# A change to a kernel

A Trainium2 kernel in raw Bass. Each change is traced through the code before it is run; then its result is given, and at the end why.

## The inputs

From the reference program:

~~~python
kernel_name = 'mk_xattn_ffn_d4_seqx_r8_a59b2f'
~~~

The reference program's inputs, by name, type and shape:

~~~text
x: float32 [32, 128, 128]
ctx_1024: float32 [32, 128, 128]
L0_xattn_Wg: float32 [128, 8]
L0_xattn_bg: float32 [8]
L0_xattn_W1: float32 [8, 128, 512]
L0_xattn_b1: float32 [8, 512]
L0_xattn_W2: float32 [8, 512, 128]
L0_xattn_b2: float32 [8, 128]
L0_ffn_centroids: float32 [8, 128]
L0_ffn_routing_bias: float32 [8]
L0_ffn_Wfc_r: float32 [8, 512, 128]
L0_ffn_Wproj_r: float32 [8, 128, 512]
L0_ffn_Wfc_sh: float32 [2, 512, 128]
L0_ffn_Wproj_sh: float32 [2, 128, 512]
L1_xattn_Wq: float32 [128, 128]
L1_xattn_bq: float32 [128]
L1_xattn_Wk: float32 [128, 128]
L1_xattn_bk: float32 [128]
L1_xattn_Wv: float32 [128, 128]
L1_xattn_bv: float32 [128]
L1_xattn_Wo: float32 [128, 128]
L1_xattn_bo: float32 [128]
L1_ffn_gate_w: float32 [8, 128]
L1_ffn_fc1_w: float32 [8, 512, 128]
L1_ffn_fc1_b: float32 [8, 1, 512]
L1_ffn_fc2_w: float32 [8, 512, 128]
L1_ffn_fc2_b: float32 [8, 1, 128]
L2_xattn_w_concat: float32 [128, 128]
L2_ffn_weight: float32 [128, 128]
L2_ffn_bias: float32 [128]
L3_xattn_Wq: float32 [16, 128, 8]
L3_xattn_Wk: float32 [16, 128, 8]
L3_xattn_Wv: float32 [16, 128, 8]
L3_xattn_Wo: float32 [128, 128]
L3_ffn_router_w: float32 [32, 128]
L3_ffn_router_bias: float32 [32]
L3_ffn_gate_w: float32 [32, 128, 128]
L3_ffn_up_w: float32 [32, 128, 128]
L3_ffn_down_w: float32 [32, 128, 128]
L3_ffn_sgate_w: float32 [512, 128]
L3_ffn_sup_w: float32 [512, 128]
L3_ffn_sdown_w: float32 [128, 512]
~~~

## The kernel

This version passes the check below. Parts that the changes do not touch are left out, as marked.

~~~python
from contextlib import ExitStack
import numpy as np
import concourse.bass as bass
from concourse import mybir
F32 = mybir.dt.float32
F32R = mybir.dt.float32r
BF16 = mybir.dt.bfloat16
F16 = mybir.dt.float16
FP8 = mybir.dt.float8e4
U32 = mybir.dt.uint32
I32 = mybir.dt.int32
ALU = mybir.AluOpType
ACT = mybir.ActivationFunctionType
AX = mybir.AxisListType
D = 128
TILES = 32
N = TILES * D
CH = 512
CHUNKS = N // CH
# ... lines 20 to 24 left out
HEADS = 16
HD = D // HEADS
PIECES = 3
GROUPS = HEADS // 4
# ... lines 29 to 36 left out
        self.sem, self.base, self.per, self.slots = sem, base, per, slots
        self.credit = per * slots
    def done(self, i):
        return i * self.per + (self.base + self.per * (1 + self.slots))
# ... lines 41 to 44 left out
        self.sem, self.count = sem, 0
# ... lines 46 to 64 left out
        sem, base = self.counters[name]
# ... lines 66 to 193 left out
def norm_phase(k, name, routed=0, add_xn=False, router=None, rows=False, columns=True):
    nc = k.nc
    SLOTS = 4
    with ExitStack() as here:
# ... lines 198 to 201 left out
        ring = None if rows else k.sb(f"{name}_xn", [128, 4, TPC, D], F32, here)
# ... lines 203 to 227 left out
        def normal(c, t):
            if rows:
                return k.rows[:, c * TPC + t, :D]
            return ring[:, c % 4, t]
# ... lines 232 to 244 left out
        def _(act):
# ... lines 246 to 269 left out
            def weigh(c):
                act.wait_ge(brought[c % SLOTS].sem, brought[c % SLOTS].done(c // SLOTS))
                for t in range(TPC):
                    i, row = c * TPC + t, got[:, c % SLOTS, t, D:]
                    done = act.activation(row, row, ACT.Copy, scale=k.gates[:, 1, i:i + 1])
# ... lines 275 to 390 left out
def send_rows(k, pool, first, end, sem):
    for m in range(first, end):
# ... lines 393 to 395 left out
def route_phase(k, name, E, top, logits, rule, blocks, size=CH, bias=None, cap=None):
    nc = k.nc
    W = TILES * E
    L = TILES * (top if cap else 1)
# ... lines 400 to 402 left out
    with ExitStack() as here:
# ... lines 404 to 412 left out
        before = k.sb(f"{name}_before", [128, 128], BF16, here)
# ... lines 414 to 417 left out
        row = k.sb(f"{name}_row", [128, E * L], F32, here)
# ... lines 419 to 519 left out
        def _(dve):
# ... lines 521 to 590 left out
            for b in range(banks):
# ... lines 592 to 595 left out
                link(dve, dve.tensor_tensor(row[:, part], cum[:, part], ps_all[b][:, :n], ALU.subtract))
                link(dve, dve.tensor_tensor(row[:, part], row[:, part], ps_in[b][:, :n], ALU.add))
            by_e = row[:].rearrange("p (e l) -> p e l", l=L)
# ... lines 599 to 613 left out
            if cap is not None:
                valid = cum[:].rearrange("p (e j t) -> p j t e", j=top, t=TILES)
                link(dve, dve.tensor_scalar(cum[:], row[:], float(cap), None, ALU.is_lt))
            link(dve, dve.tensor_tensor(by_e, by_e, spread(first_row[:], L), ALU.add))
            for j in range(top):
                if cap is not None:
                    mine = row[:].rearrange("p (e j t) -> p j t e", j=top, t=TILES)[:, j]
                    link(dve, dve.tensor_tensor(v3(eq[:]), v3(picks[:, j]), valid[:, j], ALU.mult))
                    link(dve, dve.tensor_reduce(ok[:, j], v3(eq[:]), AX.X, ALU.add))
                else:
                    mine = row[:].rearrange("p (e t) -> p t e", t=TILES)
# ... lines 625 to 657 left out
def moe_phase(k, name, kind, E, top, blocks, w_dram, bias=None, shared=0, fixed=0, blank_last=False):
# ... lines 659 to 670 left out
    ROWS_IN = 6
    OUT = 4
    with ExitStack() as here:
# ... lines 674 to 684 left out
        if shared:
# ... lines 686 to 694 left out
            first = k.counter("first_product", 2 * steps)
# ... lines 696 to 775 left out
        def _(pe):
            def shared_up(t):
# ... lines 778 to 780 left out
                for p in range(2):
# ... lines 782 to 785 left out
                    last.then_inc(first.sem, 1)
# ... lines 787 to 805 left out
            if shared:
                for s in (first, second, zturned):
# ... lines 808 to 858 left out
        def _(act):
            def shared_curve(t):
                for p in range(2):
                    act.wait_ge(first.sem, first.done(2 * t + p))
                    act.wait_ge(hsplit.sem, hsplit.free(2 * t + p))
                    act.wait_ge(second.sem, second.free(t))
                    for dst in (hf[:, p], hh[:, t % 2, p * HB:p * HB + HB]):
                        for f in range(2):
                            half = slice(f * CH, f * CH + CH)
                            last = act.activation(dst[:, half], psu[p][:, half], func)
# ... lines 869 to 892 left out
        def _(dve):
# ... lines 894 to 928 left out
            def place(b):
                row = xr[:, b % ROWS_IN]
# ... lines 931 to 934 left out
                link(dve, dve.scalar_tensor_tensor(home[:], row[:, :, D + 4], k.expert_at[:, b:b + 1], row[:, :, D],
# ... lines 936 to 956 left out
def gated_phase(k, name, E, top, w_dram, shared, choice, out):
# ... lines 958 to 969 left out
    with ExitStack() as here:
# ... lines 971 to 1003 left out
        first = k.counter("first_product", steps)
# ... lines 1005 to 1028 left out
        def pair_steps(lo, hi, one):
            for s in range(lo - 3, hi):
                for stage, ahead in (("turn", 3), ("first", 2), ("back", 1), ("second", 0)):
# ... lines 1032 to 1086 left out
        def _(pe):
            for s in (first, second, zturned):
                pe.nop().then_inc(s.sem, s.credit)
            def up(t):
# ... lines 1091 to 1098 left out
                done.then_inc(first.sem, 1)
# ... lines 1100 to 1129 left out
            def one(p, stage):
# ... lines 1131 to 1138 left out
                elif stage == "first":
# ... lines 1140 to 1142 left out
                    for u, n in enumerate(tiles):
# ... lines 1144 to 1155 left out
                else:
# ... lines 1157 to 1159 left out
                    for u, n in enumerate(tiles):
# ... lines 1161 to 1190 left out
        def _(act):
# ... lines 1192 to 1195 left out
            def curve(t):
                act.wait_ge(first.sem, first.done(t))
# ... lines 1198 to 1213 left out
            def one(p, stage):
# ... lines 1215 to 1219 left out
                elif stage == "first":
# ... lines 1221 to 1259 left out
        def _(dve):
# ... lines 1261 to 1340 left out
            def one(p, stage):
                if stage == "first":
# ... lines 1343 to 1371 left out
def attention_phase(k, name, kind, w_q=None, w_k=None, w_v=None, w_o=None, b_q=None, b_k=None, b_v=None, b_o=None,
# ... lines 1373 to 1376 left out
    scale = float(np.float32(1.0) / np.float32(np.sqrt(np.float32(HD))))
    BPC = TPC
    BODY = 2 * BPC
    NB = GROUPS if stable else 2
    with ExitStack() as here:
        flat = k.sb(f"{name}_flat", [128, 2, CH], F32R, here) if project else None
        mov = k.sb(f"{name}_mov", [128, 2, CH], F32R, here) if project else None
        stat = k.sb(f"{name}_stat", [128, 2, GROUPS, CH], F32R, here)
        ring = k.sb(f"{name}_ring", [128, 2, GROUPS, 4, 2 * D], F32R, here)
        vx = k.sb(f"{name}_vx", [128, 2, BPC, HEADS * HD], F32, here)
# ... lines 1387 to 1407 left out
        pst = [] if stable else [k.ps(f"{name}_pst{g}", here) for g in range(2)]
        pso = [k.ps(f"{name}_pso{u}", here) for u in range(2)]
        psm = k.ps(f"{name}_psm", here)
        psr = k.ps(f"{name}_psr", here)
        n_loads = 5 if stable else 1
        weights_in = k.counter("projections_in", 3 * project, 16, slots=0)
        loaded = k.counter("loaded", n_loads, 16)
        masked = [k.counter(f"masked{s}", CHUNKS, 16 * 4 * PIECES, slots=1) for s in range(2)]
        stat_in = [k.counter(f"stat_in{u}", CHUNKS // 2, 16 * PIECES, slots=1) for u in range(2)]
        mov_out = k.counter("mov_out", CHUNKS, 16 * (1 if project else 2), slots=1)
        stat_out = k.counter("stat_out", CHUNKS, 16, slots=1)
        v_in = k.counter("v_in", CHUNKS * (not project), 16, slots=1)
        wh_done = k.counter("proj_w_high", int(project))
        wl_done = k.counter("proj_w_low", int(project))
        zeroed = k.counter("zeroed", 4)
        half_zeroed = k.counter("half_zeroed", 1)
        pieces = k.counter("piece_product", 4 * CHUNKS * project, slots=1)
        piece_out = k.counter("piece_taken", 4 * CHUNKS * project, slots=1)
        tmp_high = k.counter("piece_high", 2 * CHUNKS * project, slots=1)
        mov_ready = k.counter("mov_ready", CHUNKS * project, slots=1)
        stat_ready = k.counter("stat_ready", CHUNKS * project)
        v_taken = k.counter("v_taken", CHUNKS * (not project), slots=1)
        score = k.counter("score", GROUPS * TILES, slots=32)
        curve = k.counter("curve", GROUPS * TILES)
        shift = k.counter("shift", (GROUPS - stable) * TILES)
        fronted = k.counter("own_shift", TILES, slots=0) if stable else None
        exped = k.counter("exped", GROUPS * TILES)
        tposed = k.counter("tposed", GROUPS * TILES * (not stable), slots=4)
        probs = k.counter("probs", GROUPS * TILES, slots=NB)
        values = k.counter("values", TILES, slots=8)
        padded = k.counter("padded", 2 * TILES, slots=16)
        octets = k.counter("octets", TILES, slots=1)
        rawtaken = k.counter("rawtaken", TILES)
        rawturned = k.counter("rawturned", TILES)
        inverse = k.counter("inverse", TILES)
        onorm = k.counter("onorm", TILES)
        oturned = k.counter("oturned", TILES)
        otaken = k.counter("otaken", TILES)
        oproj = k.counter("oproj", TILES)
        xadded = k.counter("xadded", TILES, slots=1)
        bo_added = k.counter("bo_added", int(stable))
        block = here.enter_context(nc.Block())
        def sweep(eng, chunk_piece, scores, item, after_first=None, before_scores=None):
            for q in range(4):
                chunk_piece(0, 0, q)
            if before_scores:
                before_scores()
            for g in range(GROUPS):
                scores(0, 0, g)
            if after_first:
                after_first()
            def body(i, first=False, last=False):
                for j in range(BODY):
                    if not (last and j >= BPC):
                        chunk_piece(i, 1 + j // BPC, j % BPC)
                    item(i, j, not (last and j == BODY - 1), not (first and j == 0))
            body(0, first=True)
            with eng.Fori(1, CHUNKS // 2 - 1) as i:
                body(i)
            body(CHUNKS // 2 - 1, last=True)
        def chunk(i, u):
            return i * 2 + u
        def batch(i, j):
            return i * BODY + j
        mov_rows, stat_rows = k.mov_rows, k.stat_rows
        by_head = mov_rows.rearrange("(g r i) c -> r i g c", r=4, i=HD)
        by_group = stat_rows.rearrange("(g x) c -> x g c", x=4 * HD)
        def group(i, j, g):
            return i * (BODY * GROUPS) + (j * GROUPS + g)
        @block.sync
        def _(sp):
            for s in [loaded, v_in, mov_out, stat_out] + stat_in + masked:
                sp.nop().then_inc(s.sem, s.credit)
            if project:
                for n, w in enumerate((w_q, w_k, w_v)):
                    sp.dma_start(wraw[:, n * D:n * D + D], w).then_inc(weights_in.sem, 16)
            if stable:
                for n, b in enumerate((b_q, b_k, b_v)):
# ... lines 1486 to 1492 stand in the diff
                        sp.wait_ge(mov_ready.sem, mov_ready.done(c))
                        sp.sem_inc(k.passed, 1)
                        sp.dma_start(mov_rows[:, cols(c, 2 * CH)], mov[:].rearrange("p s q -> p (s q)").bitcast(F32)) \
                            .then_inc(mov_out.sem, 16)
                        sp.wait_ge(stat_ready.sem, stat_ready.done(c))
                        sp.sem_inc(k.passed, 1)
                        sp.dma_start(stat_rows[:, cols(c, 2 * CH)], flat[:].rearrange("p s q -> p (s q)").bitcast(F32)) \
                            .then_inc(stat_out.sem, 16)
                    else:
                        for part in range(2):
                            sp.dma_start(mov_rows[:, bass.ds(c * (2 * CH) + part * CH, CH)]
                                         .rearrange("p (t q) -> p t q", q=D),
                                         k.context[:, cols(c, TPC), part, :].bitcast(F32)).then_inc(mov_out.sem, 16)
                        sp.dma_start(stat_rows[:, cols(c, 2 * CH)].rearrange("p (s q) -> p s q", s=2),
                                     k.xn[:, :, cols(c)].bitcast(F32)).then_inc(stat_out.sem, 16)
                        sp.wait_ge(v_taken.sem, v_taken.free(c))
                        sp.sem_inc(k.passed, 1)
                        sp.dma_start(vtmp[:], ctx_tok[:, cols(c)]).then_inc(v_in.sem, 16)
                    sp.wait_ge(mov_out.sem, mov_out.done(c))
                    sp.sem_inc(k.passed, 1)
                    for half in range(2):
                        if half == 0:
                            sp.wait_ge(zeroed.sem, zeroed.done(0))
                        else:
# ... lines 1517 to 1523 stand in the diff
                                sp.dma_start(ring[row:row + HD, half, :, h, :].bitcast(F32),
                                             by_head[h][:, :, tok]).then_inc(masked[half].sem, 16)
                        if half == 0:
                            sp.wait_ge(stat_out.sem, stat_out.done(c))
# ... lines 1528 to 1538 stand in the diff
            pool.nop().then_inc(bo_added.sem, bo_added.credit)
            pool.nop().then_inc(padded.sem, padded.credit)
            pool.memset(ring[:, 0].rearrange("p g h q -> p (g h q)").bitcast(F32), 0.0).then_inc(zeroed.sem, 1)
            pool.wait_ge(zeroed.sem, zeroed.done(0))
            pool.memset(stat[4 * HD * PIECES:].rearrange("p s g q -> p (s g q)").bitcast(F32), 0.0) \
                .then_inc(zeroed.sem, 1)
            pool.wait_ge(zeroed.sem, zeroed.done(1))
            def split(i, u, q):
                c, n, m = chunk(i, u), i * 8 + (4 * u + q), i * 4 + (2 * u + q)
                out, ready, free = (mov, mov_ready, mov_out) if q == 0 else (flat, stat_ready, stat_out)
                pool.wait_ge(piece_out.sem, piece_out.done(n))
                pool.sem_inc(k.passed, 1)
                pool.wait_ge(free.sem, free.free(c))
                pool.sem_inc(k.passed, 1)
                pool.tensor_copy(out[:, 0], ptmp).then_inc(tmp_high.sem, 1)
                pool.wait_ge(tmp_high.sem, tmp_high.done(m))
                pool.tensor_tensor(out[:, 1], ptmp, out[:, 0].bitcast(F32), ALU.subtract).then_inc(ready.sem, 1)
            if stable:
                for s in (tmp_high, mov_ready, stat_ready):
                    pool.nop().then_inc(s.sem, s.credit)
                for q in range(2):
                    split(0, 0, q)
                pool.memset(vpad.rearrange("p o h w -> p (o h w)"), 0.0).then_inc(zeroed.sem, 1)
                pool.wait_ge(zeroed.sem, zeroed.done(2))
                pool.memset(vpad[:, :, :, HD:HD + 1], 1.0).then_inc(zeroed.sem, 1)
                pool.wait_ge(zeroed.sem, zeroed.done(3))
                pool.wait_ge(loaded.sem, loaded.done(n_loads - 1))
                pool.tensor_tensor(k.X[:].rearrange("p (t d) -> p t d", d=D),
                                                k.X[:].rearrange("p (t d) -> p t d", d=D),
                                                bo.unsqueeze(1).to_broadcast([128, TILES, D]), ALU.add) \
                                                    .then_inc(bo_added.sem, 1)
            def body(i, last=False):
                for j in range(BODY):
                    u, b = j // BPC, j % BPC
                    if b == 0:
                        if project:
                            pool.wait_ge(piece_out.sem, piece_out.done(i * 8 + (4 * u + 3)))
                        else:
                            pool.wait_ge(v_taken.sem, v_taken.done(chunk(i, u)))
                    for o in range(2):
                        if o == 0:
                            pool.wait_ge(octets.sem, octets.free(i * BODY + j))
                        else:
                            pool.wait_ge(values.sem, values.free(i * BODY + (j + 7)))
                        pool.sem_inc(k.passed, 1)
                        pool.tensor_copy(vpad[:, o, :, 0:HD],
                                                    vx[:, u, b, o * OCT * HD:(o + 1) * OCT * HD]
                                                    .rearrange("p (h d) -> p h d", h=OCT)).then_inc(padded.sem, 1)
                    if stable and b < 2 and not (last and j >= BPC):
                        split(i, 1 + u, b)
            with pool.Fori(0, CHUNKS // 2 - 1) as i:
                body(i)
            body(CHUNKS // 2 - 1, last=True)
        order = (0, 1) if stable else (1, 0)
        @block.tensor
        def _(pe):
            for s in (pieces, score, tposed, octets, values, rawturned, oturned, oproj):
                pe.nop().then_inc(s.sem, s.credit)
            if project:
                pe.wait_ge(wl_done.sem, wl_done.done(0))
            def chunk_piece(i, u, q):
                if not project:
                    return
                c = chunk(i, u)
                n = i * 8 + (4 * u + q)
                pe.wait_ge(piece_out.sem, piece_out.free(n))
                if q == 3:
                    pe.wait_ge(piece_out.sem, piece_out.done(i * 8 + (4 * u + 2)))
                    for t in range(TPC):
                        last = pe.transpose(psm[:, D * t:D * t + D], vtmp[:, D * t:D * t + D], k.ident[:])
                    last.then_inc(pieces.sem, 1)
                    return
                w = order[q] if q < 2 else 2
                w = slice(w * D, w * D + D)
                if q < 2 and order[q] == 0:
                    xh, xl = (k.xn[:, part, cols(c)] for part in range(2))
                else:
                    xh, xl = (k.context[:, cols(c, TPC), part, :] for part in range(2))
                mm3(pe, psm[:], wh[:, w], wl[:, w], xh, xl).then_inc(pieces.sem, 1)
            def scores(i, j, g):
                u, b, half = (j // BPC) % 2, j % BPC, (j // 2) % 2
                if g == 0:
                    pe.wait_ge(stat_in[u].sem, stat_in[u].done(i + j // BODY))
                    pe.wait_ge(masked[half].sem, masked[half].done(i * 2 + j // BPC))
                pe.wait_ge((probs if stable else shift).sem, (probs if stable else shift).free(group(i, j, g)))
                a = slice(b * D, b * D + D)
                pe.matmul(pss[g % NB][:], stat[:, u, g, a], ring[:, half, g, :, D * (b % 2):D * (b % 2) + D],
# ... lines 1626 to 1662 left out
            def item(i, j, more, behind):
                for g in range(GROUPS):
                    if more:
                        scores(i, j + 1, g)
                    if not stable:
                        tpose(i, j, g)
                    if g == 1 and behind:
                        turn_raw(i, j - 1)
                    if g > 0:
                        times_v(i, j, g - 1)
                    if g == 3 and behind:
                        turn(i, j - 1)
                times_v(i, j, GROUPS - 1)
                if behind:
                    out(i, j - 1)
                if not more:
                    turn_raw(i, j)
                    turn(i, j)
                    out(i, j)
            def operands_clear():
                pe.wait_ge(loaded.sem, loaded.done(n_loads - 1))
                pe.wait_ge(zeroed.sem, zeroed.done(3))
                pe.wait_ge(half_zeroed.sem, half_zeroed.done(0))
            sweep(pe, chunk_piece, scores, item, before_scores=operands_clear)
        @block.scalar
        def _(act):
            for s in (exped, rawtaken, otaken) + ((curve,) if stable else (probs,)):
                act.nop().then_inc(s.sem, s.credit)
            if stable:
                nc.scalar.preload_act_table_set("natural_log_exp_and_others")
                act.wait_ge(loaded.sem, loaded.done(n_loads - 1))
            def chunk_piece(i, u, q):
                if q != 2 or not project:
                    return
                n = i * 8 + (4 * u + q)
                act.wait_ge(pieces.sem, pieces.done(n))
                act.wait_ge(piece_out.sem, piece_out.free(n))
                if stable:
                    act.activation(vtmp[:], psm[:], ACT.Identity, bias=bias[:, 2:3]).then_inc(piece_out.sem, 1)
                else:
                    act.activation(vtmp[:], psm[:], ACT.Copy).then_inc(piece_out.sem, 1)
            def scores(i, j, g):
                n = group(i, j, g)
                if stable and g == GROUPS - 1:
                    act.wait_ge(score.sem, score.done(n))
                    act.activation(rot[:, g % 2], pss[g][:], ACT.Relu, scale=-1.0).then_inc(fronted.sem, 1)
                    act.wait_ge(fronted.sem, fronted.done(batch(i, j)))
                elif stable:
                    act.wait_ge(shift.sem, shift.done(i * (BODY * (GROUPS - 1)) + (j * (GROUPS - 1) + g)))
                else:
                    act.wait_ge(shift.sem, shift.done(n))
                if stable:
                    act.wait_ge(probs.sem, probs.free(n))
                    act.activation(expd[:, g], rot[:, g % 2], ACT.Ln, bias=1.0).then_inc(curve.sem, 1)
                    act.wait_ge(curve.sem, curve.done(n))
                    act.activation(expd[:, g], expd[:, g], ACT.Exp, scale=-1.0).then_inc(exped.sem, 1)
                else:
                    act.wait_ge(tposed.sem, tposed.free(n))
                    act.activation(expd[:, g], rot[:, g % 2], ACT.Exp, scale=scale).then_inc(exped.sem, 1)
            def take_raw(i, j):
                act.wait_ge(values.sem, values.done(batch(i, j)))
                act.wait_ge(rawturned.sem, rawturned.free(batch(i, j)))
                act.activation(oraw[:, j % 2], pso[j % 2][:, :2 * D], ACT.Copy).then_inc(rawtaken.sem, 1)
            def take(i, j):
                act.wait_ge(oturned.sem, oturned.done(batch(i, j)))
                act.wait_ge(oproj.sem, oproj.free(batch(i, j)))
                act.activation(ot[:, j % 2], psr[:, :D], ACT.Copy).then_inc(otaken.sem, 1)
            def item(i, j, more, behind):
                for g in range(GROUPS):
                    if g == 0 and behind:
                        take_raw(i, j - 1)
                    if not stable:
                        act.wait_ge(tposed.sem, tposed.done(group(i, j, g)))
                        act.wait_ge(values.sem, values.free(i * BODY + (j + 6)))
                        act.activation(prob[:, j % 2, g], pst[g % 2][:], ACT.Copy).then_inc(probs.sem, 1)
                    if g == 3 and behind:
                        take(i, j - 1)
                    if more:
                        scores(i, j + 1, g)
# ... lines 1742 to 1748 stand in the diff
                    ((probs,) if stable else (curve, tmp_high, mov_ready, stat_ready)):
                dve.nop().then_inc(s.sem, s.credit)
            dve.nop().then_inc(half_zeroed.sem, half_zeroed.credit)
            if project:
                dve.wait_ge(weights_in.sem, weights_in.done(2))
                dve.tensor_copy(wh[:], wraw).then_inc(wh_done.sem, 1)
                dve.wait_ge(wh_done.sem, wh_done.done(0))
                dve.tensor_tensor(wl[:], wraw, wh[:].bitcast(F32), ALU.subtract).then_inc(wl_done.sem, 1)
                dve.wait_ge(wl_done.sem, wl_done.done(0))
            dve.wait_ge(loaded.sem, loaded.done(n_loads - 1))
            def clear_half():
                dve.memset(ring[:, 1].rearrange("p g h q -> p (g h q)").bitcast(F32), 0.0).then_inc(half_zeroed.sem, 1)
            def chunk_piece(i, u, q):
                c = chunk(i, u)
                n = i * 8 + (4 * u + q)
                if q == 2:
                    return
                if q == 3:
                    dve.wait_ge(padded.sem, padded.free(i * (4 * BPC) + (2 * u * BPC + 7)))
                    if project:
                        dve.wait_ge(pieces.sem, pieces.done(n))
                        src = psm[:]
                    else:
                        dve.wait_ge(v_in.sem, v_in.done(c))
                        src = vtmp[:]
                    ins = dve.tensor_copy(vx[:, u % 2], src.rearrange("p (b d) -> p b d", b=BPC))
                    ins.then_inc((piece_out if project else v_taken).sem, 1)
                    return
                if not project:
                    return
                dve.wait_ge(pieces.sem, pieces.done(n))
                if stable:
                    if q == 0:
                        dve.wait_ge(stat_ready.sem, stat_ready.free(i * 2 + (u + 1)))
                    else:
                        dve.wait_ge(mov_ready.sem, mov_ready.done(c))
                    dve.tensor_scalar(ptmp, psm[:], bias[:, q:q + 1], scale if q == 0 else 1.0,
                                                    ALU.add, ALU.mult).then_inc(piece_out.sem, 1)
                    return
                if q == 0:
                    dve.wait_ge(mov_out.sem, mov_out.free(c))
                    hi, lo, ready = mov[:, 0], mov[:, 1], mov_ready
                else:
                    dve.wait_ge(stat_out.sem, stat_out.free(c))
                    hi, lo, ready = flat[:, 0], flat[:, 1], stat_ready
                m = i * 4 + (2 * u + q)
                dve.tensor_copy(hi, psm[:]).then_inc(tmp_high.sem, 1)
                dve.wait_ge(tmp_high.sem, tmp_high.done(m))
                dve.tensor_tensor(lo, psm[:], hi.bitcast(F32), ALU.subtract).then_inc(ready.sem, 1)
                dve.wait_ge(ready.sem, ready.done(c))
                dve.nop().then_inc(piece_out.sem, 1)
            def front(i, j, g):
                n = group(i, j, g)
                dve.wait_ge(score.sem, score.done(n))
                if stable:
                    dve.wait_ge(curve.sem, curve.free(n))
                    dve.tensor_scalar(rot[:, g % 2], pss[g][:], -1.0, 0.0, ALU.mult, ALU.max).then_inc(shift.sem, 1)
                    return
                s3 = pss[g % 2][:].rearrange("p (h q) -> p h q", h=4)
                dve.wait_ge(shift.sem, shift.free(n))
                dve.tensor_reduce(mx[:, g % 2], s3, AX.X, ALU.max).then_inc(curve.sem, 1)
                dve.wait_ge(curve.sem, curve.done(n))
                dve.wait_ge(exped.sem, exped.free(n))
                dve.tensor_tensor(rot[:, g % 2].rearrange("p (h q) -> p h q", h=4), s3,
                                            spread(mx[:, g % 2], D), ALU.subtract).then_inc(shift.sem, 1)
            def back(i, j, g):
                dve.wait_ge(exped.sem, exped.done(group(i, j, g)))
                dve.wait_ge(values.sem, values.free(i * BODY + (j + 6)))
                dve.scalar_tensor_tensor(prob[:, j % 2, g], pss[g][:], 0.0, expd[:, g],
                                                   ALU.max, ALU.add).then_inc(probs.sem, 1)
            def scores(i, j, g):
                if not (stable and g == GROUPS - 1):
                    front(i, j, g)
                if stable and g > 1:
                    back(i, j, g - 2)
                elif stable and j > 0:
                    back(i, j - 1, GROUPS + g - 2)
            def normalise(i, j):
# ... lines 1827 to 1830 left out
                dve.reciprocal(rs[:, j % 2], o[:, :, HD]).then_inc(inverse.sem, 1)
                dve.wait_ge(inverse.sem, inverse.done(n))
                dve.wait_ge(oturned.sem, oturned.free(n))
                dve.tensor_tensor(ost[:, j % 2].rearrange("p (h d) -> p h d", d=HD), o[:, :, :HD],
                                            spread(rs[:, j % 2], HD), ALU.mult).then_inc(onorm.sem, 1)
# ... lines 1836 to 1840 left out
            def item(i, j, more, behind):
# ... lines 1842 to 1844 left out
                for g in range(GROUPS):
                    if more:
                        scores(i, j + 1, g)
# ... lines 1848 to 1857 left out
            sweep(dve, chunk_piece, scores, item, after_first, clear_half)
class ChunkNorm:
# ... lines 1860 to 1878 left out
    def statistics(self, dve, c, first, count):
        for t in range(first, first + count):
# ... lines 1881 to 1883 left out
        dve.wait_ge(self.stats.sem, self.stats.done(c * TPC + first + count - 1))
        if c >= 2 and first == 0:
            dve.wait_ge(self.normed.sem, self.normed.done(c - 2))
        for t in range(first, first + count):
# ... lines 1888 to 1935 left out
class LastNorm(ChunkNorm):
# ... lines 1937 to 1950 left out
    def statistics(self, dve, c, first, count):
        if c == 0 and first == 0:
            dve.wait_ge(self.earlier.merged.sem, self.earlier.merged.done(TILES - 1))
            dve.wait_ge(self.earlier.normed.sem, self.earlier.normed.done(CHUNKS - 1))
        ChunkNorm.statistics(self, dve, c, first, count)
# ... lines 1956 to 1984 left out
class Choice:
    WORDS = 3960
    def __init__(self, k):
# ... lines 1988 to 2014 left out
        half = CH // 2
        self.products = k.scratch[:, :half]
        self.picks = [k.scratch[:, at:at + half].bitcast(BF16).rearrange("p (j w) -> p j w", j=TOP) for at in (CH, half)]
        self.row = k.scratch[:, CH + half:CH + half + D]
        self.beyond = k.scratch[:, CH + half + D:2 * CH]
# ... lines 2020 to 2091 left out
    def choose(self, dve, n, slot, psn):
        k, E, link, last, by_tile, every_tile = self.k, self.E, self.link, self.last, self.by_tile, self.every_tile
        row, beyond, more, upto, filled, products = (self.row, self.beyond, self.more, self.upto, self.filled,
# ... lines 2095 to 2123 left out
        if (c := chunk_at(n, 43)) is not None:
# ... lines 2125 to 2131 left out
            if slot == 2:
                dve.tensor_tensor(by_tile(row), by_tile(psn[:, :D]), filled[:, :TPC], ALU.add) \
# ... lines 2134 to 2140 left out
        if (c := chunk_at(n, 44)) is not None:
            if slot == 1:
# ... lines 2143 to 2145 left out
                link(dve, dve.scalar_tensor_tensor(by_tile(beyond), by_tile(row), 0.0, every_tile(self.step_on),
                                                   ALU.is_ge, ALU.mult))
            if slot == 2:
                place = self.places[:, c // 4:c // 4 + 1]
                link(dve, dve.tensor_tensor(by_tile(row), by_tile(row), every_tile(self.held_end), ALU.add))
                link(dve, dve.tensor_tensor(row, row, beyond, ALU.add))
# ... lines 2152 to 2156 left out
        for first, shift, slots in ((0, 44, (3, 4)), (2, 46, (2, 3))):
            if (c := chunk_at(n, shift)) is not None and slot == slots[0]:
                link(dve, dve.tensor_tensor(products.rearrange("p (j w) -> p j w", j=2),
                                            self.picks[c % 2][:, first:first + 2],
                                            row.unsqueeze(1).to_broadcast([128, 2, D]), ALU.mult))
            if (c := chunk_at(n, shift + slots[1] // 4)) is not None and slot == slots[1] % 4:
                link(dve, dve.tensor_reduce(self.at[:, first:first + 2],
                                            products.rearrange("p (j t e) -> p j t e", j=2, e=E), AX.X, ALU.add))
                if first == 2:
# ... lines 2166 to 2177 left out
def stream_phase(k, name, wo_first, ctx_tok, quant, w_q, w_k, w_v, wo_second, router, w_experts):
    nc = k.nc
    scale = float(np.float32(1.0) / np.float32(np.sqrt(np.float32(HD))))
    BPC = TPC
    ITEMS = 2 * TILES
    PARTS = 2 * CHUNKS
    SLOTS = 3
    HALVES = ITEMS // 2
    QUARTER = 2 * HR
    ROWS = 4 * HD * PIECES
# ... lines 2188 to 2190 left out
    with ExitStack() as here:
        ring = k.sb(f"{name}_ring", [128, SLOTS, GROUPS, 4, 2 * D], F32R, here)
        k.kept = k.sb("kept", [128, Choice.WORDS], F32, here)
        choice = Choice(k)
        stat = k.sb(f"{name}_stat", [128, 2, GROUPS, CH], F32R, here)
        vx = k.sb(f"{name}_vx", [128, 2, BPC, HEADS * HD], F32, here)
# ... lines 2197 to 2225 left out
        before = ChunkNorm(k, "na", None, xh4, kept=choice.norm_area)
        middle = ChunkNorm(k, "nb", here, xh5, by_act=True)
        after = ChunkNorm(k, "nc", here, xh6)
# ... lines 2229 to 2233 left out
        masked = [k.counter(f"masked{s}", -(-(HALVES - s) // SLOTS), 16 * 4 * PIECES, slots=0) for s in range(SLOTS)]
        stat_in = [k.counter(f"stat_in{u}", CHUNKS, 16 * PIECES, slots=0) for u in range(2)]
        mov_out = [k.counter(f"keys_out{u}", CHUNKS, 16 * 2, slots=0) for u in range(2)]
        stat_out = [k.counter(f"queries_out{u}", CHUNKS, 16, slots=0) for u in range(2)]
# ... lines 2238 to 2241 left out
        zeroed = k.counter("zeroed", 6, slots=0)
# ... lines 2243 to 2287 left out
        def piece(C, q):
            return 4 * (C - CHUNKS) + q
        mov_rows, stat_rows = k.mov_long, k.stat_long
        by_head = mov_rows.rearrange("(g r i) c -> r i g c", r=4, i=HD)
        by_group = stat_rows.rearrange("(g x) c -> x g c", x=4 * HD)
        @block.sync
        def _(sp):
# ... lines 2295 to 2300 left out
            def store_keys(C):
# ... lines 2302 to 2304 left out
                for part in range(2):
                    sp.dma_start(mov_rows[:, C * 2 * CH + part * CH:C * 2 * CH + part * CH + CH]
                                 .rearrange("p (t q) -> p t q", q=D),
                                 k.context[:, c * TPC:c * TPC + TPC, part, :].bitcast(F32)) \
                        .then_inc(mov_out[C % 2].sem, 16)
            def store_queries(C):
# ... lines 2311 to 2315 left out
                sp.dma_start(stat_rows[:, C * 2 * CH:(C + 1) * 2 * CH].rearrange("p (s q) -> p s q", s=2),
                             k.xn[:, :, c * CH:c * CH + CH].bitcast(F32)).then_inc(stat_out[C % 2].sem, 16)
# ... lines 2318 to 2322 left out
            def fetch_keys(half):
                C, s = half // 2, half % SLOTS
                if half == 0:
                    sp.wait_ge(zeroed.sem, zeroed.done(3))
                elif half < SLOTS:
                    sp.wait_ge(slot_zeroed.sem, slot_zeroed.done(s - 1))
                else:
                    sp.wait_ge(fit.sem, fit.done(GROUPS * (2 * (half - SLOTS) + 2) - 1))
                sp.wait_ge(mov_out[C % 2].sem, mov_out[C % 2].done(C // 2))
                for part_row, part in enumerate((0, 1, 0)):
                    for h in range(4):
                        row = 4 * HD * part_row + HD * h
                        tok = C * 2 * CH + part * CH + 2 * D * (half % 2)
                        sp.dma_start(ring[row:row + HD, slot_of(s), :, h, :].bitcast(F32), by_head[h][:, :, tok:tok + 2 * D]) \
                            .then_inc(masked[s].sem, 16)
            def fetch_queries(C):
                if C >= 2:
                    sp.wait_ge(fit.sem, fit.done(GROUPS * BPC * (C - 1) - 1))
                sp.wait_ge(stat_out[C % 2].sem, stat_out[C % 2].done(C // 2))
                for part_row, part in enumerate((0, 0, 1)):
                    row = 4 * HD * part_row
                    tok = C * 2 * CH + part * CH
                    sp.dma_start(stat[row:row + 4 * HD, C % 2].bitcast(F32), by_group[:, :, tok:tok + CH]) \
                        .then_inc(stat_in[C % 2].sem, 16)
# ... lines 2347 to 2356 left out
            for n, w in enumerate((w_q, w_k, w_v)):
# ... lines 2358 to 2385 left out
            for u in range(2):
                sp.wait_ge(mov_out[u].sem, mov_out[u].done(CHUNKS - 1))
                sp.wait_ge(stat_out[u].sem, stat_out[u].done(CHUNKS - 1))
# ... lines 2389 to 2393 left out
        def _(pool):
            last_rows = own[ROWS:]
            pool.memset(last_rows, 0.0).then_inc(zeroed.sem, 1)
            pool.wait_ge(zeroed.sem, zeroed.done(0))
            for part in range(2):
                pool.affine_select(out=last_rows, in_=last_rows, compare_op=ALU.not_equal, fill=-1.0, base=-HEADS * part,
                                   pattern=[[-1, HEADS]], channel_multiplier=1).then_inc(zeroed.sem, 1)
                pool.wait_ge(zeroed.sem, zeroed.done(1 + part))
            pool.memset(ring[:ROWS, slot_of(0)].rearrange("p g h q -> p (g h q)").bitcast(F32), 0.0).then_inc(zeroed.sem, 1)
            pool.wait_ge(zeroed.sem, zeroed.done(3))
            pool.memset(vpad.rearrange("p o h w -> p (o h w)"), 0.0).then_inc(zeroed.sem, 1)
            pool.wait_ge(zeroed.sem, zeroed.done(4))
            pool.memset(vpad[:, :, :, HD:HD + 1], 1.0).then_inc(zeroed.sem, 1)
            pool.wait_ge(zeroed.sem, zeroed.done(5))
            def split(n):
# ... lines 2409 to 2414 left out
                if q == KEYS:
                    pool.wait_ge(mov_out[c % 2].sem, mov_out[c % 2].done(c // 2))
# ... lines 2417 to 2421 left out
                pool.wait_ge(piece_out.sem, piece_out.done(piece(C, q)))
# ... lines 2423 to 2425 left out
            def add_returned(c, first):
                m = 2 * (c - 2) + first // 2
                if first == 0:
                    pool.wait_ge(brought[c % 2].sem, brought[c % 2].done(c // 2))
                for j in range(2):
                    for t in range(first, first + 2):
                        i = c * TPC + t
                        row = got[:, c % 2, t, cols(j, D)]
                        last = pool.tensor_scalar(row, row, k.gates[:, j, i:i + 1], None, ALU.mult)
                last.then_inc(weighed_rows.sem, 1)
                pool.wait_ge(weighed_rows.sem, weighed_rows.done(m))
                x = k.X[:, cols(2 * c + first // 2, 2 * D)].rearrange("p (t d) -> p t d", d=D)
                for j in range(2):
                    pool.tensor_tensor(x, x, got[:, c % 2, first:first + 2, cols(j, D)], ALU.add) \
# ... lines 2440 to 2446 left out
            def item(n):
# ... lines 2448 to 2450 left out
                elif b == 0:
                    pool.wait_ge(piece_out.sem, piece_out.done(piece(C, TURN)))
                for o in range(2):
# ... lines 2454 to 2456 left out
                    pool.tensor_copy(vpad[:, o, :, 0:HD], vx[:, C % 2, b, o * OCT * HD:(o + 1) * OCT * HD]
# ... lines 2458 to 2495 left out
            for n in range(ITEMS):
                item(n)
        @block.tensor
        def _(pe):
# ... lines 2500 to 2534 left out
            def chunk_piece(n):
# ... lines 2536 to 2538 left out
                c, m = C - CHUNKS, piece(C, q)
# ... lines 2540 to 2554 left out
            def scores(n, g):
                C, b, half = n // BPC, n % BPC, n // 2
                s, m = half % SLOTS, GROUPS * n + g
                if g == 0:
                    pe.wait_ge(stat_in[C % 2].sem, stat_in[C % 2].done(C // 2))
                    pe.wait_ge(masked[s].sem, masked[s].done(half // SLOTS))
                if m >= 2:
                    pe.wait_ge(maxed.sem, maxed.done(m - 2))
                pe.matmul(pss[g % 2][:], stat[:ROWS, C % 2, g, b * D:b * D + D],
                          ring[:ROWS, slot_of(s), g, :, D * (n % 2):D * (n % 2) + D], start=True, stop=True).then_inc(score.sem, 1)
# ... lines 2565 to 2570 left out
            def shifted(n, g):
# ... lines 2572 to 2576 left out
                for h in range(4):
                    last = pe.matmul(psx[g % 2][:, D * h:D * h + D], ring[:, slot_of(s), g, h, D * (n % 2):D * (n % 2) + D],
                                     stat[:, C % 2, g, b * D:b * D + D], start=True, stop=True)
# ... lines 2580 to 2615 left out
            def item(n):
                more, behind = n + 1 < ITEMS, n > 0
                if more:
                    scores(n + 1, 0)
                    scores(n + 1, 1)
# ... lines 2621 to 2625 left out
                chunk_piece(n)
                shifted(n, 0)
                if more:
                    scores(n + 1, 2)
# ... lines 2630 to 2632 left out
                if more:
                    scores(n + 1, 3)
# ... lines 2635 to 2650 left out
                if more:
                    if next_piece(n) is not None:
                        pe.wait_ge(piece_out.sem, piece_out.done(piece(*next_piece(n))))
# ... lines 2654 to 2664 left out
            for g in range(GROUPS):
                scores(0, g)
            turn_max(0)
            for n in range(ITEMS):
                item(n)
        @block.scalar
        def _(act):
            nc.scalar.preload_act_table_set("natural_log_exp_and_others")
            def choose_early(n):
                if (c := chunk_at(n, 40)) is not None:
                    act.wait_ge(stat_out[c % 2].sem, stat_out[c % 2].done((CHUNKS + c) // 2))
# ... lines 2676 to 2686 left out
            def own_rows(s):
                act.activation(ring[ROWS:, slot_of(s)].rearrange("p g h q -> p (g h) q"), spread(own[ROWS:], 2 * D),
# ... lines 2689 to 2694 left out
            def chunk_piece(n):
# ... lines 2696 to 2698 left out
                m = piece(C, q)
# ... lines 2700 to 2710 left out
            def keep_max(n):
                C, b = n // BPC, n % BPC
                act.wait_ge(max_turned.sem, max_turned.done(n))
                act.activation(stat[ROWS:, C % 2, :, b * D:b * D + D],
# ... lines 2715 to 2732 left out
            def item(n):
# ... lines 2734 to 2736 left out
                chunk_piece(n)
# ... lines 2738 to 2755 left out
                if (c := chunk_at(n, 13)) is not None:
                    high(after, high6, c, stat_out[c % 2])
# ... lines 2758 to 2771 left out
            act.wait_ge(zeroed.sem, zeroed.done(2))
# ... lines 2773 to 2779 left out
            for n in range(ITEMS):
                item(n)
        @block.vector
        def _(dve):
# ... lines 2784 to 2811 left out
            def normalise(n):
# ... lines 2813 to 2816 left out
                dve.reciprocal(rs[:, n % 2], o[:, :, HD]).then_inc(inverse.sem, 1)
# ... lines 2818 to 2820 left out
                dve.tensor_tensor(ost[:, n % 2].rearrange("p (h d) -> p h d", d=HD), o[:, :, :HD],
                                  spread(rs[:, n % 2], HD), ALU.mult).then_inc(onorm.sem, 1)
# ... lines 2823 to 2871 left out
            def item(n):
# ... lines 2873 to 2894 left out
            dve.memset(ring[:ROWS, slot_of(1)].rearrange("p g h q -> p (g h q)").bitcast(F32), 0.0).then_inc(slot_zeroed.sem, 1)
# ... lines 2896 to 2909 left out
            dve.memset(ring[:ROWS, slot_of(2)].rearrange("p g h q -> p (g h q)").bitcast(F32), 0.0).then_inc(slot_zeroed.sem, 1)
            dve.wait_ge(added_rows.sem, added_rows.done(1))
            before.statistics(dve, 2, 0, 2)
            for n in range(ITEMS):
                item(n)
    return choice
def network(nc, a, out):
    with ExitStack() as ctx:
# ... lines 2918 to 2938 left out
        k.mov_rows, k.stat_rows = (nc.dram_tensor(f"{s}_rows", (128, 2 * N), F32, kind="Internal").ap()
                                   for s in ("mov", "stat"))
        k.mov_long, k.stat_long = (nc.dram_tensor(f"{s}_long", (128, 4 * N), F32, kind="Internal").ap()
                                   for s in ("mov", "stat"))
# ... lines 2943 to 2979 left out
def _lay_out(v):
# ... lines 2981 to 2983 left out
    def first(w):
# ... lines 2985 to 3003 left out
    laid = {
        "x": tokens(v["x"]), "ctxT": v["ctx_1024"].reshape(N, D).T, "ctx_tok": tokens(v["ctx_1024"]),
        "L0x_Wg": v["L0_xattn_Wg"], "L0x_bg": v["L0_xattn_bg"],
        "L0x_w": pack(first(v["L0_xattn_W1"]), second(v["L0_xattn_W2"])),
        "L0x_b1": bias1(v["L0_xattn_b1"]), "L0x_b2": v["L0_xattn_b2"].T,
        "L0f_cT": v["L0_ffn_centroids"].T, "L0f_rb": v["L0_ffn_routing_bias"],
        "L0f_w": pack(first(t(fc)), second(t(proj))),
# ... lines 3011 to 3013 left out
        "L1f_w": pack(first(t(v["L1_ffn_fc1_w"])), second(v["L1_ffn_fc2_w"])),
# ... lines 3015 to 3018 left out
        "L3f_w": pack(first(t(gate)), first(t(up)), second(down)),
# ... lines 3020 to 3033 left out
~~~

## The check

Each version is built for the chip and then run in the instruction-level simulator with its race detector on. The run must end, and the outputs must be finite and agree with the reference within bounds. A version can fail by a data race, a semaphore race, a deadlock, NaN or inf, wrong values, a read of memory that it has not written, or a refusal by the build. The simulator fills memory that was never written with NaN and refuses most reads of bytes that still belong to an earlier tile.

## Change 1, to the kernel above

~~~diff
--- before.py
+++ after.py
@@ -1486,7 +1486,7 @@
                     sp.dma_start(bias[:, n:n + 1], b).then_inc(loaded.sem, 16)
                 sp.dma_start(bo, b_o.partition_broadcast(128)).then_inc(loaded.sem, 16)
             sp.dma_start(wo[:], w_o).then_inc(loaded.sem, 16)
-            with sp.Fori(0, CHUNKS // 2) as i:
+            def body(i, first=False):
                 for u in range(2):
                     c = chunk(i, u)
                     if project:
@@ -1517,7 +1517,7 @@
                             sp.wait_ge(half_zeroed.sem, half_zeroed.done(0))
                         sp.wait_ge(score.sem, score.free(i * (4 * 8) + ((2 * u + half) * 8 + 23)))
                         sp.sem_inc(k.passed, 1)
-                        for piece, part in enumerate((0, 1, 0)):
+                        for piece, part in enumerate((0, 1, 0)[:2 if first and u == half == 0 else 3]):
                             for h in range(4):
                                 row = 4 * HD * piece + HD * h
                                 tok = bass.ds(c * (2 * CH) + part * CH + 2 * D * half, 2 * D)
@@ -1528,11 +1528,14 @@
                             sp.sem_inc(k.passed, 1)
                             sp.wait_ge(score.sem, score.free(i * (2 * GROUPS * BPC) + (u * GROUPS * BPC + 15)))
                             sp.sem_inc(k.passed, 1)
-                            for piece, part in enumerate((0, 0, 1)):
+                            for piece, part in enumerate(() if first and u == 0 else (0, 0, 1)):
                                 row = 4 * HD * piece
                                 sp.dma_start(stat[row:row + 4 * HD, u].bitcast(F32),
                                              by_group[:, :, bass.ds(c * (2 * CH) + part * CH, CH)]) \
                                     .then_inc(stat_in[u].sem, 16)
+            body(0, first=True)
+            with sp.Fori(1, CHUNKS // 2) as i:
+                body(i)
         @block.gpsimd
         def _(pool):
             pool.nop().then_inc(zeroed.sem, zeroed.credit)
@@ -1742,7 +1745,20 @@
                 if not more:
                     take_raw(i, j)
                     take(i, j)
-            sweep(act, chunk_piece, scores, item)
+            def first_fetch():
+                act.wait_ge(mov_out.sem, mov_out.done(0))
+                act.wait_ge(zeroed.sem, zeroed.done(0))
+                for h in range(4):
+                    row = 8 * HD + HD * h
+                    act.dma_start(ring[row:row + HD, 0, :, h, :].bitcast(F32), by_head[h][:, :, :2 * D]) \
+                        .then_inc(masked[0].sem, 16)
+                act.wait_ge(stat_out.sem, stat_out.done(0))
+                act.wait_ge(zeroed.sem, zeroed.done(1))
+                for piece, part in enumerate((0, 0, 1)):
+                    row = 4 * HD * piece
+                    act.dma_start(stat[row:row + 4 * HD, 0].bitcast(F32), by_group[:, :, part * CH:part * CH + CH]) \
+                        .then_inc(stat_in[0].sem, 16)
+            sweep(act, chunk_piece, scores, item, before_scores=first_fetch)
         @block.vector
         def _(dve):
             for s in (wh_done, wl_done, piece_out, v_taken, shift, inverse, onorm, xadded) + \
~~~

### Trace

1. The diff, hunk by hunk.
 - Hunk 1: the SP loop `sp.Fori(0, CHUNKS // 2)` becomes `def body(i, first=False)`.
 - Hunk 2: the fetch into `ring[.., half, ..]` (sem `masked[half]`) runs pieces 0 and 1 only when `first and u == half == 0`.
 - Hunk 3: the fetch into `stat[.., u]` (sem `stat_in[u]`) runs no piece when `first and u == 0`. Then come `body(0, first=True)` and `sp.Fori(1, CHUNKS // 2)`.
 - Hunk 4: ACT gains `first_fetch`, with waits on `mov_out`, `zeroed`, `stat_out`, then four DMAs into ring rows from 64 and three into `stat[.., 0]`. It is passed as `before_scores`.

2. Loop trips. CHUNKS = 4096/512 = 8. Formerly i = 0..3, giving c = 0..7. Now `body(0)` gives c = 0, 1 and the Fori gives i = 1, 2, 3, so c = 2..7. No chunk is lost or doubled. With i = 0 the expressions `chunk(0, u)`, `done(c)` and `bass.ds(c * (2 * CH) + ...)` are plain integers. `sweep` likewise calls `chunk_piece(0, 0, q)` with integers, and that reaches `cols(c)`. The split is sound.

3. Which transfers moved? `(0, 1, 0)[:2 if first and u == half == 0 else 3]` parses as a slice ending at 2 or 3. Only c = 0, half 0 loses piece 2, part 0. Its rows are 4*8*2 + 8h = 64, 72, 80, 88, and its columns are 0 + 0 + 0 to 256. ACT writes `row = 8 * HD + HD * h`, the same rows, with source columns `:2 * D` = 0..255 and shape (8, 4, 256) on both sides. For `stat[.., 0]`, c = 0: ACT uses rows 0, 32, 64, parts (0, 0, 1), and columns `part * CH` to `part * CH + CH`, shape (32, 4, 512), equal to the removed SP form. Every byte is written exactly once.

4. Counts. `masked[0]` has per = 16*4*3 = 192 and slots = 1, so credit is 192 and `done(0)` = base + 384. SP's eight DMAs add 128, ACT's four add 64: base + 192 + 192 = base + 384. `stat_in[0]` has per 48: credit 48 plus ACT's 3*16 gives base + 96 = `done(0)`. `masked[1]` and `stat_in[1]` are untouched. PE's waits need all of the increments, whatever order the two queues finish in. The Trainium skill says a DMA's full increment is what shows its data landed, and here the sum is the full one.

5. Could a later round's increment fill PE's `masked[0].done(0)` before ACT's four have landed? The next SP fetch into half 0 is c = 1: `score.free(0 + 2*8 + 23)` = free(39). With 32 slots of credit that is product 39 - 32 = 7, hence score(0, 1, 3). PE issues that product after its g == 0 wait on `masked[0].done(0)`. So no c = 1 increment precedes the full 192. For `stat_in[0]` the next fetch is c = 2, i = 1: free(32 + 15) = free(47), product 15, the last score of chunk 0, again behind `stat_in[0].done(0)`. A middle trip, i = 2, u = 0, half 0, waits free(64 + 23) = 87, product 55, as before. The last, i = 3, is unchanged too. The same waits order SP's overwrite of ring rows 64..95 and of `stat[.., 0]` behind ACT's writes and PE's reads.

6. Does ACT read DRAM before it is stored? `act.wait_ge(mov_out.sem, mov_out.done(0))` precedes the reads into `ring`, and `stat_out.done(0)` precedes the reads into `stat`. Could c = 1 partial increments satisfy either? In the unprojected form SP reaches the c = 1 stores without waiting for ACT, since half 1's `score.free(31)` is met by the credit of 32. However, SP itself passes `sp.wait_ge(mov_out.sem, mov_out.done(c))` and `stat_out.done(c)` for c = 0 before issuing anything of c = 1. All c = 0 increments are therefore in before the first c = 1 one, and ACT's threshold has a single meaning. With projection, c = 1 `mov_ready` follows DVE's c = 1 piece, which comes after DVE's scores of batch 0, so it follows ACT's fetch. Chunk 1 stores use columns 1024..2047, apart from the columns 0..1023 being read.

7. Memset against fetch. Pool zeroes all of `ring[:, 0]` and signals `zeroed` at step 0; ACT waits `zeroed.done(0)`. Pool zeroes `stat[96:]`; ACT writes stat rows 0..95, disjoint, and waits `done(1)` besides. Pool waits on its own `zeroed` between memsets, so these thresholds are ordered. ACT's rows 64..95 are apart from SP's 0..63, so the two queues' concurrent DMAs do not overlap.

8. Deadlock? `sweep` runs ACT's q = 0..3, then `first_fetch`, then scores. ACT's q = 2 waits `pieces.done(2)` and a `piece_out` already due from DVE's q = 1. `mov_ready` and `stat_ready` for c = 0 come from PE pieces 0 and 1, DVE and (stable) Pool; none needs ACT's later work. SP's c = 0 stores wait only for these. Pool's `zeroed` 0 and 1 come ahead of its splits. DVE's q = 3 needs PE's q = 3, which needs ACT's q = 2, already issued before the new waits. SP's half 1 needs `half_zeroed` from DVE's `clear_half`, with no ACT dependence. PE then waits for ACT's DMAs, and ACT's scores wait for PE through DVE, but the DMAs are issued first. No cycle closes.

9. Legality. The Trainium skill lists ACT as an HWDGE issuer; the transfers are plain F32 copies between DRAM and SBUF, with no cast since the destination is bitcast to F32. Partitions sit in dim 0. `by_head` and `by_group` are defined ahead of the blocks. No buffer or semaphore is added. The left-out lines of `k.counter` define `free`; the printed `done` and `credit` with slots fit the reading used above.

10. Weighing. No fault has been found. The riskiest new access is ACT's fetch into ring rows 64..95 sharing `masked[0]` with SP; PE's wait for the full 384 and SP's `score.free(39)` wait close it. The forecast is that the version passes.

Verdict before the run: it passes the check (chance of passing: 90 in 100).

### Result

The version passed the check.

## Why change 1 passed

A near version deadlocked:

~~~text
DeadlockException: Deadlock detected!
simulate(): machine quiescent with 5 timeline(s) still parked — deadlock:
  Core 0: PE waits for SP, SP waits for PL, PL waits for PE.
  The program has branches, so an instruction said to be still to come may never run.
  Core 0: PE is stuck at I-33355 (FusedRegOps, just before kernel.py:1628): s_stat_in0 (Sem186) is 192 and must be >= 240. SP I-14557 (DMACopy, kernel.py:2361) would add 16, but comes 128 instructions after I-12160, where SP is stuck; 23 more instructions would add to it.
[cut]
~~~

From that version to this one:

~~~diff
--- before.py
+++ after.py
@@ -1535,5 +1535,5 @@
                                     .then_inc(stat_in[u].sem, 16)
             body(0, first=True)
-            with sp.Fori(1, CHUNKS // 2 - 1) as i:
+            with sp.Fori(1, CHUNKS // 2) as i:
                 body(i)
         @block.gpsimd
~~~

The place most easily broken is the trip count. `with sp.Fori(0, CHUNKS // 2) as i:` became `def body(i, first=False):`, called as `body(0, first=True)` and then under `with sp.Fori(1, CHUNKS // 2) as i:`. CHUNKS is 8, so i = 0, 1, 2, 3 and SP still serves chunks 0 to 7. PE's sweep covers the same four trips, the last through `body(CHUNKS // 2 - 1, last=True)`.

The near version stopped at `CHUNKS // 2 - 1`, so SP ran i = 0, 1, 2 and never fetched chunks 6 and 7. The rule comes from the code: `stat_in` has 16 * 3 = 48 per fetch and one slot of credit, so `done(3)` is base + 3 * 48 + 96 = base + 240. Credit plus three fetches gives base + 192. With base 0, which the numbers fit, that is the message's "192 and must be >= 240" on s_stat_in0.

PE stands there. SP has left the loop and is stuck at I-12160, 128 instructions before I-14557, the DMACopy that the message names. It waits for Pool, and Pool for PE. Which line I-12160 belongs to is not printed.

On a chip. No chip run of this version is shown, and a pass in the simulator leaves that open.

The trace in hindsight. Step 2 decided it: i = 1, 2, 3 gives chunks 2 to 7, "No chunk is lost or doubled". The near run shows that a lost trip hangs PE. Steps 4 and 5 add what makes the counts safe: `done(0)` of `stat_in[0]` is base + 96, and `score.free(39)` and `free(47)` mean products 7 and 15.

Two false phrases, both in step 8. One is "ACT's scores wait for PE through DVE": in the stable form the `g == GROUPS - 1` score waits on `score.sem` directly. The other is "with no ACT dependence", said of `clear_half`: with projection it follows DVE's q = 3, which needs PE's q = 3 and so ACT's q = 2. That ACT work comes before the new waits, so the conclusion of the step stands.

Steps 5 and 6 read `free` from left-out lines; step 9 admits this. The pass settles, for the simulator, the doubts over shared counts and over a cycle.

To carry over. When the first trip of a loop is peeled off on one engine, recount the remaining trips against the sweeps of the engines that wait on its semaphores, and compare the last `done(i)` with credit plus all increments.
